# A change to a kernel

A Trainium2 kernel in raw Bass. Each change is traced through the code before it is run; then its result is given, and at the end why.

## The inputs

From the reference program:

~~~python
kernel_name = 'mk_adaln_d1_jaxref_r4_dd7f69'
_drawn_inputs = setup_inputs
def setup_inputs(seed: int=0):
    np.random.seed(seed)
    _w = jnp.asarray
    def _L0_attn_setup():
        import jax, jax.numpy as jnp
        import numpy as np
        BH = 32
        BW = 32
        key = jax.random.key(seed)
        k1, k2, k3, k4 = jax.random.split(key, 4)
        B, S, K, N = (2, 512, 1024, 1024)
        data = jax.random.normal(k1, (B, S, K), dtype=jnp.float32)
        weight = jax.random.normal(k2, (N, K), dtype=jnp.float32) * 0.02
        bias = jax.random.normal(k3, (N,), dtype=jnp.float32) * 0.02
        Nb, Kb = (N // BH, K // BW)
        block_on = jax.random.uniform(k4, (Nb, Kb)) < 0.3
        mask = jnp.repeat(jnp.repeat(block_on, BH, axis=0), BW, axis=1).astype(jnp.int32)
        return {'data': data, 'mask': mask, 'weight': weight, 'bias': bias}
    _L0_attn_in = _L0_attn_setup()
    def _L0_ffn_setup():
        import jax, jax.numpy as jnp
        import numpy as np
        D_MODEL = 1024
        D_FF = 2752
        def _dequant_matmul(x, w_int, s):
            w = w_int.astype(jnp.float32) * s
            return x @ w.T
        key = jax.random.key(seed)
        ks = jax.random.split(key, 7)
        x = jax.random.normal(ks[0], (4, 512, D_MODEL), dtype=jnp.float32)
        gate_w = jax.random.randint(ks[1], (D_FF, D_MODEL), -128, 128, dtype=jnp.int32)
        up_w = jax.random.randint(ks[2], (D_FF, D_MODEL), -128, 128, dtype=jnp.int32)
        down_w = jax.random.randint(ks[3], (D_MODEL, D_FF), -128, 128, dtype=jnp.int32)
        gate_s = jax.random.uniform(ks[4], (D_FF, 1), dtype=jnp.float32) * 0.01
        up_s = jax.random.uniform(ks[5], (D_FF, 1), dtype=jnp.float32) * 0.01
        down_s = jax.random.uniform(ks[6], (D_MODEL, 1), dtype=jnp.float32) * 0.01
        return {'x': x, 'gate_w': gate_w, 'gate_s': gate_s, 'up_w': up_w, 'up_s': up_s, 'down_w': down_w, 'down_s': down_s}
    _L0_ffn_in = _L0_ffn_setup()
    _L0_c = _w((lambda *s: np.random.randn(*s).astype(np.float32) * 0.05)(1, 1024))
    _L0_wmod = _w((lambda *s: np.random.randn(*s).astype(np.float32) * 0.05)(1024, 6 * 1024) * 1024 ** (-0.5))
    _d = {'L0_attn_data': _L0_attn_in['data'], 'L0_attn_mask': _L0_attn_in['mask'], 'L0_attn_weight': _L0_attn_in['weight'], 'L0_attn_bias': _L0_attn_in['bias'], 'L0_ffn_gate_w': _L0_ffn_in['gate_w'], 'L0_ffn_gate_s': _L0_ffn_in['gate_s'], 'L0_ffn_up_w': _L0_ffn_in['up_w'], 'L0_ffn_up_s': _L0_ffn_in['up_s'], 'L0_ffn_down_w': _L0_ffn_in['down_w'], 'L0_ffn_down_s': _L0_ffn_in['down_s'], 'L0_c': _L0_c, 'L0_wmod': _L0_wmod}
    _x0 = _d['L0_attn_data']
    _d['L0_attn_data'] = jax.random.normal(jax.random.fold_in(jax.random.key(seed), 1), (1, 2048, 1024), dtype=_x0.dtype)
    del _x0
    return _d
def setup_inputs(seed=0):
    import zlib
    import numpy as np
    out = dict(_drawn_inputs(seed))
    spreads = {}
    factors = {'L0_attn_bias': 7.937}
    for name, (base, spread) in spreads.items():
        noise = np.random.default_rng([zlib.crc32(name.encode()), seed]).standard_normal(out[name].shape)
        drawn = base * np.exp(spread * noise) if base else spread * noise
        out[name] = jnp.asarray(drawn.astype(out[name].dtype))
    for name, factor in factors.items():
        out[name] = (out[name] * factor).astype(out[name].dtype)
    return out
~~~

## The kernel

This version passes the check below. Parts that the changes do not touch are left out, as marked.

~~~python
from contextlib import ExitStack
import concourse.bass as bass
from concourse import mybir
F32 = mybir.dt.float32
F16 = mybir.dt.float16
I32 = mybir.dt.int32
ALU = mybir.AluOpType
ACT = mybir.ActivationFunctionType
AXX = mybir.AxisListType.X
P = 128
EPS = 1e-5
GATE_FLOOR = 0.25
def adaln_kernel(nc, data, mask, weight, bias, gate_w, gate_s, up_w, up_s, down_w, down_s, c_in, wmod, out):
    T, D = data.shape[1], data.shape[2]
# ... lines 15 to 17 left out
    KT = D // P
    KA = D // A
    NT = T // P
    H = 512
# ... lines 22 to 24 left out
    assert FL == P // 2 and FT % 2 == 1 and D == 2 * H and KA == KT * Q and NT == 16 and FT == 21
# ... lines 26 to 29 left out
    LAST = NT - 1
    NBLK = 2
    NJ = 4
    NC = 7
# ... lines 34 to 38 left out
    W11, W21, WT3, W22, WT1, WT2, WT4 = range(NC)
# ... lines 40 to 43 left out
    x1_d = nc.dram_tensor("x1_scratch", (NT, P, D), F32).ap()
# ... lines 45 to 50 left out
    wl_d = nc.dram_tensor("down_left_scratch", (P, 2, 3, H), F16).ap()
# ... lines 52 to 58 left out
    with ExitStack() as ctx:
        ctx.enter_context(nc.allow_non_contiguous_dma(reason="the scales of the weights, once, 22 KB"))
        def sem(name):
            return ctx.enter_context(nc.semaphore(name))
        small = ctx.enter_context(nc.sbuf_tensor("small", [P, SMALL], F32))
        ident = ctx.enter_context(nc.sbuf_tensor("ident", [P, P], F32))[:, :]
# ... lines 65 to 145 left out
        QL = 4 * (NT // 2) - 1
        HQ = H // 2
        O_H2 = [0, O_X + 3 * SLICE_W]
        O_WD = {W11: HB, W21: HB + SLICE_W, WT2: O_STG, WT1: O_SLICE, WT3: O_X, W22: O_X + SLICE_W, WT4: O_X + 2 * SLICE_W}
# ... lines 150 to 153 left out
        O_WL = O_WC + SLOT_B
        wl = at(O_WL, 2 * 6 * H, F16).rearrange("p (c k d) -> p c k d", c=2, k=3)
# ... lines 156 to 181 left out
        def cols(n):
            used[0] += n
            assert used[0] <= SMALL
            return small[:, used[0] - n:used[0]]
        NF = FT + 1
        cvec = cols(KT)
        csil = cols(KT)
        colm = cols(4 * KT)
        sgs = cols(NF)
        sus = cols(NF)
        mag = cols(NF)
        bnst = [cols(12) for _ in range(2)]
        mv = [[cols(2)] * 6, [cols(2) for _ in range(6)]]
        ve = [cols(1) for _ in range(2)]
        rstd = [[cols(1)] * 6, [cols(1) for _ in range(6)]]
        mhalf = cols(1)
        eps = cols(1)
        one = cols(1)
        two = cols(1)
        share = cols(1)
        bmx = cols(4)
        bma = cols(4)
        bdiag = cols(4)
        brow = cols(1)
        b1, g1, p1, s1, i1, b2, u2, p2, s2, i2 = (cols(1) for _ in range(10))
        pA = ctx.enter_context(nc.psum_tensor("pA", [P, 4, H], F32))
# ... lines 208 to 215 stand in the diff
        turned_low = [pA[:, 1, :], pA[:, 3, :], pB[:, 0, :], pB[:, 1, :]]
        def turned_at(u):
            return (turned if u < KT else turned_low)[u % 4]
        def move_rows(u):
            half, r = u % 2, TURNS[u // 2]
            return (wT[:, 4 * half:4 * half + 4, P * r:P * (r + 1)], turned_at(u).rearrange("p (c n) -> p c n", n=P))
        rowp = [pB[:, 2:4, :].rearrange("p h n -> p (h n)"), pB[:, 2:4, :].rearrange("p h n -> p (h n)")]
        bank = [pA[:, k, :] for k in range(4)] + [pB[:, k, :] for k in range(4)]
        run_bank, one_bank, five_bank = [bank[0], bank[3]], [bank[1], bank[4]], [bank[2], bank[5]]
        tail_bank = [bank[6], bank[7]]
        drun, done_, dfive = (bank[6], bank[7]), (bank[0], bank[1]), (bank[2], bank[3])
        consts_set = sem("consts_set")
        c_loaded = sem("c_loaded")
        silu_c_done = sem("silu_c_done")
        scales_loaded = sem("scales_loaded")
        bias_loaded = sem("bias_loaded")
        down_s_loaded = sem("down_s_loaded")
        piece_loaded = [sem(f"piece_loaded{m}") for m in range(10)]
        row_summed = sem("row_summed")
        row_copied = sem("row_copied")
        evacuated = sem("evacuated")
        dve_summed = sem("dve_summed")
        acc_used = sem("acc_used")
        cols2_copied = sem("cols2_copied")
        slice_loaded = [sem(f"slice_loaded{k}") for k in range(2)]
        slice_summed = sem("slice_summed")
        bounds_turned = sem("bounds_turned")
        bounds_max = sem("bounds_max")
        bma_copied = sem("bma_copied")
# ... lines 245 to 257 left out
        bounds_in = sem("bounds_in")
        bounds_out = sem("bounds_out")
# ... lines 260 to 271 left out
        pair_free = sem("pair_free")
# ... lines 273 to 303 left out
        tail_ready = sem("tail_ready")
        tail_stored = sem("tail_stored")
        wd_loaded = [sem(f"wd_loaded{m}") for m in range(NC)]
        wl_loaded = sem("wl_loaded")
# ... lines 308 to 322 left out
        GROUPS = [(c, b) for b in range(2) for c in range(SK)]
        GROUPS += [(c, b) for c in range(SK, FT - SK) for b in range(2)]
        GROUPS += [(c, b) for b in range(2) for c in range(FT - SK, FT)]
        NG = len(GROUPS)
        TAIL_BEFORE = {GROUPS.index((FT - 1, 0)): 0, NG - 2: 1}
# ... lines 328 to 337 left out
        for k in range(NG):
# ... lines 339 to 356 left out
        dn_index = {u: n for n, u in enumerate(w for w in range(NUNIT) if UNITS[w][0] in ("dn", "dnl"))}
        TAIL_UNIT = [k[0] for k in UNITS].index("tail")
        def down_stores(n):
            return sum(0 if kind == "dn" and d < 4 else 2 if f == 2 else 1 for kind, d, f in DOWN[:n])
        OUTS = {"even": (A11, S3), "odd": (A12, A22, S1, S2, S4), "plain": (A12, A22)}
        STORES = {A11: (out_even, even_stored), A12: (out_a, a_stored), S1: (out_s12, s12_stored), S4: (out_s4, s4_stored)}
        HOME = {A11: A11, S3: A11, A12: A12, A22: A12, S1: S1, S2: S1, S4: S4}
        def kind_of(g):
            c = GROUPS[g][0]
            return "plain" if c == FT - 1 else ("even", "odd")[c % 2]
        def outs_until(g, m):
            return sum(len(OUTS[kind_of(i)]) for i in range(g)) + OUTS[kind_of(g)].index(m) + 1
        def stores_before(g, home, blk=None):
            return sum(1 + (kind_of(i) == "plain") for i in range(g)
                       if home in OUTS[kind_of(i)] and blk in (None, GROUPS[i][1]))
        def groups_before(g, kind):
            return sum(1 for i in range(g) if kind_of(i) == kind)
        def partner(g):
            c, b = GROUPS[g]
            return GROUPS.index((c - 1, b))
        def value_of(g, m):
            b = GROUPS[g][1]
            if m in (S3, S4):
                return gate[1]
            if m == A11:
                return keep[b][0]
# ... lines 383 to 391 stand in the diff
            return t % 2
        def place(t):
            return t if t < 6 else t % 2
        def x1_of(t):
            return x1_late[t - 2] if 2 <= t < 6 else x1[t % 2]
        def hf_of(r):
            return hf_late if r in (2, 3) else hf
        def tb_of(r):
            return tb_late if r in (2, 3) else tb
        def wait_summed(eng, m):
            n = SUMMED.index(m) + 1
            eng.wait_ge(dve_summed, n + sum(1 for k in SUMMED[:n] if 6 <= k < 10))
        def mask_rows(eng, r, masked):
            w = wst[r].rearrange("p (b i) -> p b i", i=Q)
            bits = msum[:, NB * r:NB * (r + 1)].rearrange("p (b o) -> p b o", o=1).to_broadcast([P, NB, Q])
            eng.tensor_tensor(w, w, bits, ALU.mult).then_inc(masked, 1)
        def combos_of(t):
            j = t // 2
            return bc0[j] if j < NJ else bc1[j - NJ] if j - NJ >= 2 else stage
        def stored_pair(q):
            b, j = q // NJ, q % NJ
            return NJ * b + (PLACE[j] if b else j)
        last_five = [bank[2][:, 0:H // 2], bank[4][:, H // 2:H]]
        def store_outs(sp, g, home):
            c, b = GROUPS[g]
            buf, stored = STORES[home]
# ... lines 418 to 427 left out
        def store_tail(sp, blk, half):
            sp.wait_ge(tail_ready, 2 * blk + half + 1)
# ... lines 430 to 438 left out
        def _(sp):
            def load_x(t):
                sp.dma_start(xt[par(t)], x_v[t]).then_inc(x_loaded[par(t)], 16)
            def load_piece(m):
                if m in (4, 6):
                    sp.wait_ge(row_summed, m // 2 - 1)
                elif m == 5:
                    wait_summed(sp, 1)
                elif m == 7:
                    sp.wait_ge(row_summed, 3)
                elif m == 8:
                    sp.wait_ge(mask_summed, KT)
                elif m == 9:
# ... lines 452 to 454 left out
            def load_unit(u):
# ... lines 456 to 459 left out
                for a in range(A):
# ... lines 461 to 463 left out
                    elif kind == "tail":
# ... lines 465 to 467 left out
                    elif kind == "dn":
# ... lines 469 to 495 left out
            sp.dma_start(gab, bias.rearrange("(o n) -> o n", o=1).to_broadcast([P, D])).then_inc(bias_loaded, 16)
# ... lines 497 to 503 left out
            for t in range(1, NT + 1):
                if t <= LAST - 3:
# ... lines 506 to 514 left out
            sp.wait_ge(attn_done, NT)
# ... lines 516 to 519 left out
            def wait_h2_stored(blk):
                for home, (_, stored) in STORES.items():
                    sp.wait_ge(stored, 16 * stores_before(last_of_blk[blk] + 1, home))
                sp.wait_ge(tail_stored, 32 * (blk + 1))
            def load_h2(q):
                if q >= 2:
                    sp.wait_ge(down_done, down_count(q - 2, 3))
                sp.dma_start(h2i[q % 2].rearrange("p i m s t -> p (i m s t)"), h2_d[stored_pair(q)])\
                  .then_inc(h2_loaded[q % 2], 16)
                sp.dma_start(hli[q % 2].rearrange("p h s t -> p (h s t)"),
                             hl_d[stored_pair(q)].rearrange("p h s t -> p (h s t)")).then_inc(h2_loaded[q % 2], 16)
            def load_wd(m):
                sp.dma_start(at(O_WD[m], SLICE_W, F16), wd_d[:, m].rearrange("p q i d -> p (q i d)")).then_inc(wd_loaded[m], 16)
            def load_x1(e):
                if e >= 4:
                    sp.wait_ge(res_stored[e % 4], 16 * (e // 4))
                n, h = result_at(e)
                sp.dma_start(io[e % 4], x1_d[n, :, h * H:(h + 1) * H]).then_inc(x1_loaded[e % 4], 16)
            group_of = {u: g for g, us in turned_in.items() for u in us}
            for g in range(NG + 1):
                k = g - SLICE_GROUP + 1
                if 2 <= k < KT:
                    sp.wait_ge(slice_summed, k - 1)
                    sp.dma_start(gb_slice[k % 2], mod_v[:, k, 5 * D:6 * D]).then_inc(slice_loaded[k % 2], 16)
                elif k == KT:
                    sp.wait_ge(slice_summed, KT - 1)
                    sp.dma_start(down_s_row, down_s.rearrange("n o -> o n").to_broadcast([P, D])).then_inc(down_s_loaded, 16)
# ... lines 547 to 552 stand in the diff
                if g:
                    store_outs(sp, g - 1, A11 if kind_of(g - 1) == "even" else A12)
                if g and kind_of(g - 1) == "odd":
                    store_outs(sp, g - 1, S1)
                for u in loads[1:]:
                    load_unit(u)
                if g and kind_of(g - 1) == "odd":
                    store_outs(sp, g - 1, S4)
                if g == SLICE_GROUP - 1:
                    sp.wait_ge(lo_ready, NT)
                    sp.wait_ge(hi_ready, NT)
                    for k in range(2):
                        sp.dma_start(gb_slice[k % 2], mod_v[:, k, 5 * D:6 * D]).then_inc(slice_loaded[k % 2], 16)
                if g == last_of_blk[0] + 1:
                    sp.wait_ge(p3_done, last_of_blk[0] + 1)
                    sp.wait_ge(tail_done, 2)
                    sp.wait_ge(unit_cast, NUNIT)
                    wait_h2_stored(0)
                    load_h2(0)
                    sp.wait_ge(down_stored, 16 * down_stores(NDN))
# ... lines 573 to 581 stand in the diff
                    for k in range(2):
                        sp.wait_ge(x1_stored[k], 16 * (NT - 4) // 2)
                    sp.wait_ge(x1_late_stored, 16 * 4)
                    for e in range(4):
                        load_x1(e)
            wait_h2_stored(1)
            load_h2(1)
            for e in range(QL + 1):
                n, h = result_at(e)
                if e == QL:
                    for part in range(2):
                        cs = slice(HQ * part, HQ * (part + 1))
                        sp.wait_ge(res_ready, e + 1 + part)
                        sp.dma_start(out_v[n, :, H * h + HQ * part:H * h + HQ * (part + 1)], io[e % 4][:, cs])\
                          .then_inc(last_stored, 16)
                    break
                sp.wait_ge(res_ready, e + 1)
                sp.dma_start(out_v[n, :, h * H:(h + 1) * H], io[e % 4]).then_inc(res_stored[e % 4], 16)
                if e + 4 <= QL:
                    load_x1(e + 4)
                if e % 4 == 3 and e // 4 + 2 < NT // 2:
                    load_h2(e // 4 + 2)
            for k in range(4):
                sp.wait_ge(res_stored[k], 16 * ((QL + 1) // 4) - (16 if k == QL % 4 else 0))
            sp.wait_ge(last_stored, 32)
        @block.gpsimd
        def _(pool):
            pool.memset(small[:, :], 0.0).then_inc(consts_set, 1)
            pool.memset(ident, 0.0).then_inc(consts_set, 1)
            pool.memset(blk1, 0.0).then_inc(consts_set, 1)
            pool.wait_ge(consts_set, 3)
            pool.affine_select(out=ident, in_=ident, compare_op=ALU.not_equal, fill=1.0, base=0,
# ... lines 614 to 619 left out
            for v, value in ((mhalf, -0.5), (eps, EPS), (one, 1.0), (two, 2.0), (share, 1.0 / P)):
# ... lines 621 to 674 left out
            for t in range(NT + 1):
                if 6 <= t <= LAST - 2:
# ... lines 677 to 686 left out
                if t in SUMS_AT:
                    sums(SUMS_AT[t])
                if t <= LAST:
                    rstd_of(1, t)
                if t <= LAST:
                    pool.wait_ge(x1_ready, t + 1)
                if t <= LAST - 2:
                    add_bias(t + 2)
                if t <= LAST:
# ... lines 696 to 709 left out
            def combine_down(u):
# ... lines 711 to 713 left out
                if kind == "dnl":
                    pool.tensor_tensor(dlast[:, D:D + H], dlast[:, 0:H], dlast[:, H:D], ALU.subtract).then_inc(down_combined, 1)
                    pool.wait_ge(down_combined, 1)
                    pool.dma_start(wl_d[:, 1].rearrange("p k d -> p (k d)"), dlast).then_inc(down_stored, 16)
# ... lines 718 to 720 left out
                pool.tensor_tensor(w[:, WT1], w[:, WT3], w[:, W11], ALU.subtract).then_inc(down_combined, 1)
                pool.wait_ge(down_combined, n + 1)
                pool.tensor_tensor(w[:, WT3], w[:, W22], w[:, WT3], ALU.subtract).then_inc(down_combined, 1)
                pool.tensor_tensor(w[:, WT2], w[:, W22], w[:, WT1], ALU.subtract).then_inc(down_combined, 1)
# ... lines 725 to 731 left out
                if f == 2:
                    pool.dma_start(wl_d[:, 0, :, P * (d - 4):P * (d - 3)], dleft).then_inc(down_stored, 16)
# ... lines 734 to 736 left out
            pool.wait_ge(lo_ready, LAST - 1)
            pair_sums(2)
            for g in range(NG + 1):
                if g == 1:
                    sums(LAST)
# ... lines 742 to 747 left out
                if g < NG:
# ... lines 749 to 752 left out
        def _(act):
# ... lines 754 to 776 left out
            def evacuate(t):
                act.wait_ge(attn_done, t + 1)
                act.activation(x1[t], pA[:, 2 * t:2 * t + 2, :].rearrange("p h n -> p (h n)"), ACT.Copy)\
# ... lines 780 to 789 left out
            def second_input(r):
                act.wait_ge(t_done[1], r + 1)
                if r in (4, 5):
                    act.wait_ge(lo_ready, 2)
                elif r >= 6:
                    act.wait_ge(lo_ready, r if r % 2 == 0 else r - 1)
                shift_scale(hf_of(r)[par(r)].rearrange("p (c t) -> p c t", c=KT), z2T_c, 1).then_inc(hf_ready, 1)
            def hi_part(r):
                dst = combos_of(r)
                hf0, hf1 = hf_of(r)
                if r == 8:
                    act.wait_ge(z_done[1], 6)
                    act.wait_ge(x1_late_stored, 16 * 4)
                if r % 2 == 0:
                    act.wait_ge(hf_ready, r + 1)
                    if r in (10, 12):
                        act.wait_ge(stage_stored, 16 * (r - 8) // 2)
                    if r == 14:
                        act.wait_ge(attn_done, NT)
                    act.activation(dst[:, B11:B21 + 1, 0], hf0.rearrange("p (m e) -> p m e", m=2), ACT.Copy)\
                       .then_inc(hi_ready, 1)
                else:
                    act.wait_ge(sums_ready, 4 * (r // 2) + 4)
                    act.activation(dst[:, T1:B22 + 1, 0], hf1.rearrange("p (m e) -> p m e", m=2), ACT.Copy)
                    act.activation(dst[:, T3:T2 + 1, 0], tb_of(r).rearrange("p (m e) -> p m e", m=2), ACT.Copy)
                    act.activation(dst[:, T4, 0], hf0[:, H:2 * H], ACT.Copy).then_inc(hi_ready, 1)
            def cast_unit(u):
                kind, c, g = UNITS[u]
                act.wait_ge(unit_turned, u + 1)
                if kind == "gu":
                    if c == NWC - 1 and g == 0:
                        for k in range(2):
                            act.wait_ge(x1_stored[k], 16 * (NT - 4) // 2)
                        act.wait_ge(z_done[1], NT)
                    if c >= NWC and g == 0:
                        act.wait_ge(p3_done, last_group_of(c - NWC) + 1)
                    dst = wc[c % NWC][:, (A11, S3)[g]:(A11, S3)[g] + 2]
                    act.activation(dst.rearrange("p m c f -> p (m c f)"), trn_of(u), ACT.Copy).then_inc(unit_cast, 1)
                elif kind == "tail":
                    act.wait_ge(p3_done, last_group_of(c - NWC) + 1)
                    act.activation(wc[c % NWC][:, 0:2].rearrange("p m c f -> p (m c f)"), trn_of(u), ACT.Copy)\
                       .then_inc(unit_cast, 1)
                elif kind == "dn":
                    act.wait_ge(down_stored, 16 * down_stores(dn_index[u]))
                    n, far = F_SIZE[g], int(c >= 4)
                    src = trn_of(u)[:, 0:n * P].rearrange("p (c d) -> p c d", d=P)
                    if n % 2:
                        act.activation(dleft[:, far], src[:, n - 1], ACT.Copy)
                    src = trn_of(u)[:, 0:n // 2 * 2 * P].rearrange("p (i o d) -> p o i d", o=2, d=P)
                    act.activation(dcast[:, 2 * far:2 * far + 2, 0:n // 2], src, ACT.Copy)\
                       .then_inc(unit_cast, 1)
                else:
                    act.wait_ge(gb_ready, 1)
                    act.activation(dlast[0:FL, 0:D], trn_of(u)[0:FL, :], ACT.Copy)
                    act.activation(dlast[FL:P, 0:D], trn_of(u)[FL:P, :], ACT.Copy, scale=1.0 / LO).then_inc(unit_cast, 1)
            evacuate(0)
            turn_out(2)
            evacuate(1)
# ... lines 848 to 853 stand in the diff
                    hi_part(t - 3)
                if t == 5:
# ... lines 856 to 874 stand in the diff
                    second_input(t - 2)
                if 9 <= t < 9 + EARLY:
                    cast_unit(t - 9)
            def take(dst, src):
                return act.activation(dst, src, ACT.Copy)
            def hi_of(g, m):
                kind = kind_of(g)
                if m in (S1, S2, S4):
                    act.wait_ge(s_ready, 3 * groups_before(g, "odd") + (S1, S2, S4).index(m) + 1)
                elif m == S3:
                    act.wait_ge(s3_ready, groups_before(g, "even") + 1)
                else:
                    act.wait_ge((prod1_ready, prod2_ready)[m == A22], g + 1)
                home = HOME[m]
                buf, stored = STORES[home]
                if stores_before(g, home):
                    act.wait_ge(stored, 16 * stores_before(g, home))
                if m == S4 and g < SK:
                    act.wait_ge(lo_ready, NT)
                k = [x for x in ORDER if HOME[x] == home].index(m)
                act.activation(buf[:, k, 0], value_of(g, m).rearrange("p (j t) -> p j t", j=NJ), ACT.Copy,
                               scale=1.0 / LO).then_inc(h2_hi, 1)
            def silu_of(g, half):
                c, _ = GROUPS[g]
                act.wait_ge((gate1_ready, gate2_ready)[half], g + 1)
                act.activation(gate[half], gate[half], ACT.Silu, scale=sgs[:, c:c + 1])\
                   .then_inc((silu1_ready, silu2_ready)[half], 1)
            def tail_of(blk, half):
# ... lines 903 to 905 left out
                if n:
                    act.wait_ge(tail_ready, n)
# ... lines 908 to 914 left out
            act.wait_ge(z_done[0], NT)
            act.wait_ge(xg_ready, NT)
            for g in range(NG + 1):
# ... lines 918 to 922 left out
                if g < NG:
# ... lines 924 to 928 left out
                    if g == 0:
                        hi_part(LAST - 2)
                if g == 2:
                    hi_part(LAST)
                if g:
                    silu_of(g - 1, 1)
                if g < NG:
# ... lines 936 to 940 left out
                if g == 1:
                    second_input(LAST)
# ... lines 943 to 945 left out
                if g < NG:
# ... lines 947 to 949 left out
                    if g == 0:
                        second_input(LAST - 1)
                        hi_part(LAST - 1)
# ... lines 953 to 958 left out
                if g < NG:
# ... lines 960 to 962 left out
            for q in range(NT // 2):
# ... lines 964 to 969 left out
        def _(pe):
            def transpose(L, t):
                z, dst, taken = ((z1, z1T, hT1_ready), (z2, z2T, hf_ready))[L]
                zc = z.rearrange("p (c k) -> p c k", c=KT)
                pe.wait_ge(z_done[L], t + 1)
                if t >= 1:
                    pe.wait_ge(taken, t)
                for c in range(KT):
                    last = pe.transpose(dst[:, c // 4, (c % 4) * P:(c % 4 + 1) * P], zc[:, c], ident)
                last.then_inc(t_done[L], 1)
            def attend(t, h, ks=range(KT)):
                if h == 0 and ks[0] == 0:
                    pe.wait_ge(hT1_ready, t + 1)
                    if t in (2, 3):
                        pe.wait_ge(evacuated, t - 1)
                    elif t >= 4:
                        pe.wait_ge(pair_free, t - 3)
                for c in ks:
                    last = pe.matmul(pA[:, 2 * par(t) + h, :], hT1[par(t)][:, c, :], wT[:, c, h * H:(h + 1) * H],
                                     start=(c == 0), stop=(c == KT - 1))
                if h == 1 and c == KT - 1:
                    last.then_inc(attn_done, 1)
            def columns(v, dst):
                if v < 2:
                    pe.wait_ge(row_copied, 2 * v + 1)
                    if v == 0:
                        wait_summed(pe, 1)
                else:
                    for h in range(2):
                        wait_summed(pe, 2 * v + h)
                for c in range(KT):
                    rhs = share if 2 * v + c // 4 in ROWS else one
                    last = pe.matmul(dst[:, c:c + 1], acc[v][:, P * c:P * (c + 1)], rhs, start=True, stop=True)
                last.then_inc(acc_used, 1)
            def gate_row(v, dst):
# ... lines 1005 to 1009 left out
                for h in range(2):
                    last = pe.matmul(dst[:, h * H:(h + 1) * H], two.to_broadcast([P, P]), acc[v][:, h * H:(h + 1) * H],
# ... lines 1012 to 1019 left out
            def row_sum(k, ts=range(KT)):
# ... lines 1021 to 1024 left out
                for t in ts:
                    last = pe.matmul(rowsum[k], csil[:, t:t + 1].to_broadcast([P, P]), w[:, t],
# ... lines 1027 to 1029 left out
            def turn_rows(n):
# ... lines 1031 to 1035 left out
                for half in range(2):
# ... lines 1037 to 1039 left out
                    elif u in (10, 11):
                        pe.wait_ge(hT1_ready, 2)
                    elif u >= 12:
                        pe.wait_ge(wT_ready, u - 7)
                    for c in range(4):
                        d = 4 * half + c
                        last = pe.transpose(turned_at(u)[:, P * c:P * (c + 1)], wst[r][:, P * d:P * (d + 1)], ident)
# ... lines 1047 to 1049 left out
            pe.wait_ge(silu_c_done, 1)
            row_sum(0)
            columns(0, colp[:, 0:KT])
            row_sum(1)
            row_sum(2, range(0, 5))
            mask_total_of(0)
            row_sum(2, range(5, KT))
            columns(1, colp[:, KT:2 * KT])
            for n in range(4):
                turn_rows(n)
            transpose(0, 1)
            pe.wait_ge(wT_by_dve, 4)
            pe.wait_ge(wT_ready, 4)
            attend(0, 0, range(0, 3))
            mask_total_of(1)
            attend(0, 0, range(3, KT))
            turn_rows(4)
            for n in range(5, KT):
                attend(1, 0, range(2 * n - 10, 2 * n - 8))
                turn_rows(n)
            attend(1, 0, range(6, KT))
            pe.wait_ge(wT_ready, 2 * KT - 4)
            attend(0, 1)
            pe.wait_ge(mask_bits, 2)
            pe.wait_ge(cols1_ready, 2)
            gate_row(2, rowp[0])
            transpose(0, 2)
# ... lines 1077 to 1106 stand in the diff
                n = len(terms)
                for i, (m, mv_) in enumerate(terms):
                    for c in range(KT // 2):
                        for s in range(2):
                            begin = first and i == 0 and c == 0 and s == 0
                            last = pe.matmul(ps, w[:, m, c], bc[b][:, mv_, s, c], start=begin,
                                             stop=(i == n - 1 and c == KT // 2 - 1 and s == 1), skip_group_check=True)
                last.then_inc(done, 1)
            def third(g):
                c, b = GROUPS[g]
                pe.wait_ge(up2_ready, g + 1)
                product(five_bank[g % 2], b, wc[c % NWC], [(S4, B22)], False, p3_done)
            def tail(blk):
                pe.wait_ge(unit_cast, TAIL_UNIT + 1)
                w = wc[FT % NWC]
                if blk:
                    pe.wait_ge(tail_ready, 2)
                product(tail_bank[0], blk, w, [(0, B11), (1, B21)], True, tail_done)
                product(tail_bank[1], blk, w, [(0, B11), (0, T1), (1, B22)], True, tail_done)
            for g in range(NG):
                c, b = GROUPS[g]
                k, w = g % 2, wc[c % NWC]
                if g in TAIL_BEFORE:
                    tail(TAIL_BEFORE[g])
                pe.wait_ge(pair_ready, c + 1)
                if g == 0:
                    pe.wait_ge(lo_ready, 2 * NJ)
                    pe.wait_ge(hi_ready, 2 * NJ)
                    pe.wait_ge(pair_free, LAST - 2)
                if g == 1:
                    pe.wait_ge(pair_free, NT - 2)
                    pe.wait_ge(hT1_ready, NT)
                if g == SK:
                    pe.wait_ge(bc1_loaded, 32)
                    pe.wait_ge(lo_ready, NT)
                    pe.wait_ge(hi_ready, NT)
# ... lines 1143 to 1147 left out
                if g == 1:
                    transpose(1, LAST)
# ... lines 1150 to 1154 left out
                if g == 0:
                    pe.wait_ge(pair_free, NT - 2)
# ... lines 1157 to 1163 left out
                if g == SLICE_GROUP + KT + 1:
                    pe.wait_ge(hf_ready, NT)
                    gate_row(5, rowp[1])
            third(NG - 1)
            def down_product(q, banks, am, bm, first=True, left=None, last=True):
# ... lines 1169 to 1174 left out
                if left is not None:
                    tile, k = left
                    pe.matmul(banks[0], hl[:, tile, 0], wl[:, 0, k], start=False, stop=False, skip_group_check=True)
                    pe.matmul(banks[1], hl[:, tile, 1], wl[:, 0, k], start=False, stop=last, skip_group_check=True)
                    mm = pe.matmul(banks[0], hl[:, tile, 2], wl[:, 1, k], start=False, stop=last, skip_group_check=True)
                mm.then_inc(down_done, 1)
            def last_fifth(q):
                h = h2i[q % 2]
                am = ORDER.index(S1)
                for i in range(NPR):
                    pe.matmul(dfive[1], h[:, i, am, 1], wd[WT1][:, i], start=(i == 0), stop=False, skip_group_check=True)
                for part in range(2):
                    for i in range(NPR):
                        mm = pe.matmul(last_five[part], h[:, i, am, 0], wd[WT1][:, i, 2 * part:2 * part + 2],
                                       start=(i == 0), stop=False, skip_group_check=True)
                mm.then_inc(down_done, 1)
            def last_product(q):
# ... lines 1192 to 1195 left out
                pe.matmul(dfive[1], hl[:, 0, 1], wl[:, 0, 1], start=False, stop=True, skip_group_check=True)\
                  .then_inc(down_done, 1)
                for part in range(2):
# ... lines 1199 to 1202 left out
                    for s, c in ((0, 0), (2, 1)):
                        mm = pe.matmul(last_five[part], hl[:, 0, s], wl[:, c, 1, cs], start=False, stop=(c == 1),
                                       skip_group_check=True)
                    mm.then_inc(down_done, 1)
            NQ = NT // 2
            for q in range(NQ):
                if q == 0:
                    pe.wait_ge(tail_ready, 4)
# ... lines 1211 to 1216 left out
                if q == 0:
                    pe.wait_ge(gate1_ready, NG)
                    pe.wait_ge(up1_ready, NG)
                    pe.wait_ge(wd_loaded[W21], 16)
                    pe.wait_ge(wl_loaded, 16)
# ... lines 1222 to 1228 left out
                if q == 0:
                    pe.wait_ge(gate2_ready, NG)
                    pe.wait_ge(wd_loaded[WT1], 16)
                else:
                    pe.wait_ge(read_out, 4 * q)
                if q < NQ - 1:
                    down_product(q, dfive, S1, WT1)
# ... lines 1236 to 1253 left out
        def _(dve):
# ... lines 1255 to 1265 left out
            def normalise(L, t):
                z, src = ((z1, xt[par(t)]), (z2, x1_of(t)))[L]
                dve.wait_ge(rstd_done[L], t + 1)
                if t >= 1:
                    dve.wait_ge(t_done[L], t)
                if L:
                    z = z.rearrange("p (c a i) -> p a c i", c=KT, a=A)
                    src = src.rearrange("p (a c i) -> p a c i", c=KT, a=A)
                dve.tensor_scalar(z, src, mv[L][place(t)][:, 0:1], rstd[L][place(t)], ALU.subtract, ALU.mult).then_inc(z_done[L], 1)
# ... lines 1275 to 1277 left out
            def norm1(t):
                stats1(t)
                normalise(0, t)
# ... lines 1281 to 1285 left out
            def residual(t):
# ... lines 1287 to 1291 left out
                ps = pA[:, 2 * par(t):2 * par(t) + 2, :].rearrange("p h n -> p (h n)")
                dve.tensor_tensor(x1_of(t), ps, ga, ALU.mult).then_inc(pair_free, 1)
                dve.wait_ge(pair_free, t - 1)
# ... lines 1295 to 1299 left out
            def turn_unit(u):
# ... lines 1301 to 1304 left out
                if kind in ("gu", "tail"):
                    if u == EARLY + 1:
                        dve.wait_ge(t_done[0], NT)
                        dve.wait_ge(x1_stored[1], 16 * (NT - 4) // 2)
                        dve.wait_ge(z_done[1], NT)
                    dve.transpose(trn_of(u).rearrange("p (c b i) -> p c b i", c=KT, b=A),
                                  s.rearrange("p (b c i) -> p c b i", b=A, c=KT)).then_inc(unit_turned, 1)
                elif kind == "dn":
# ... lines 1313 to 1317 left out
            def lo_part(r):
                dst = combos_of(r)
                hf0, hf1 = hf_of(r)
                dve.wait_ge(hi_ready, r + 1)
                if r % 2 == 0:
                    dve.tensor_tensor(dst[:, B11:B21 + 1, 1], hf0.rearrange("p (m e) -> p m e", m=2),
                                      dst[:, B11:B21 + 1, 0], ALU.subtract).then_inc(lo_ready, 1)
                else:
                    dve.tensor_tensor(dst[:, T1:B22 + 1, 1], hf1.rearrange("p (m e) -> p m e", m=2),
                                      dst[:, T1:B22 + 1, 0], ALU.subtract)
                    dve.tensor_tensor(dst[:, T3:T2 + 1, 1], tb_of(r).rearrange("p (m e) -> p m e", m=2),
                                      dst[:, T3:T2 + 1, 0], ALU.subtract)
                    dve.tensor_tensor(dst[:, T4, 1], hf0[:, H:2 * H], dst[:, T4, 0], ALU.subtract)\
                       .then_inc(lo_ready, 1)
# ... lines 1332 to 1393 left out
            def bound_of(k, v):
                m = mag[:, 0:v.shape[1]]
                link(dve.scalar_tensor_tensor(out=m, in0=v, scalar=-1.0, in1=v, op0=ALU.mult, op1=ALU.max))
                dve.tensor_reduce(bmx[:, k:k + 1], m, AXX, ALU.max).then_inc(bounds_in, 1)
                dve.wait_ge(bounds_in, (k + 2) % 4 + 1)
            def cols2():
                dve.wait_ge(acc_used, 5)
                link(dve.tensor_copy(s_b, colp2[:, 0:KT]))
                dve.tensor_scalar(one_cb, colp2[:, KT:2 * KT], 1.0, None, ALU.add).then_inc(cols2_copied, 1)
# ... lines 1403 to 1405 left out
            def maxima():
                dve.wait_ge(bounds_turned, 1)
                dve.tensor_reduce(brow[0:4], boundT[0:4, :], AXX, ALU.max).then_inc(bounds_max, 1)
                dve.wait_ge(bounds_max, 1)
                dve.tensor_scalar(bdiag[0:4], ident[0:4, 0:4], brow[0:4], None, ALU.mult).then_inc(bounds_max, 1)
            def scales():
                dve.wait_ge(bounds_out, 1)
                dve.tensor_copy(bma, boundp).then_inc(bma_copied, 1)
                dve.wait_ge(bma_copied, 1)
# ... lines 1415 to 1436 left out
                    dve.wait_ge(slice_summed, k)
                    dve.scalar_tensor_tensor(out=gbs, in0=gb_slice[k % 2], scalar=csil[:, k:k + 1], in1=gbs,
                                             op0=ALU.mult, op1=ALU.add).then_inc(slice_summed, 1)
            def gate_b():
                dve.wait_ge(acc_used, 6)
                clamp_gate(gbs, gb_sign, rowp[1])
                dve.wait_ge(down_s_loaded, 16)
                dve.scalar_tensor_tensor(out=gbs, in0=gbs, scalar=i2, in1=down_s_row,
                                         op0=ALU.mult, op1=ALU.mult).then_inc(gb_ready, 1)
            stats1(3)
            gate_a()
            normalise(0, 3)
            residual_of_evacuated(0)
            sum_half(3, 0)
            normalise(1, 0)
            residual_of_evacuated(1)
            stats1(4)
            dve.wait_ge(scales_loaded, 16 * 2 * (A + 1))
            bound_of(2, sgs)
            bound_of(3, sus)
            sum_half(3, 1)
            normalise(0, 4)
            residual(2)
            stats1(5)
            sum_half(4, 0)
            normalise(0, 5)
# ... lines 1463 to 1470 stand in the diff
            maxima()
            normalise(0, 7)
            scales()
            residual(5)
# ... lines 1475 to 1482 stand in the diff
                if 11 <= t <= LAST:
                    lo_part(t - 3)
                if t <= LAST - 2:
# ... lines 1486 to 1497 stand in the diff
                return dve.tensor_tensor(dst, ps, snap, ALU.add)
            def times(g, half):
                c, b = GROUPS[g]
                dst = up[half]
                if kind_of(g) == "even":
                    dst = keep[b][half]
                    earlier = [i for i in range(g) if kind_of(i) == "odd" and GROUPS[i][1] == b]
                    if earlier:
                        dve.wait_ge(h2_lo, outs_until(earlier[-1], S4))
                    elif b:
                        dve.wait_ge(t_done[1], NT)
                dve.wait_ge((silu1_ready, silu2_ready)[half], g + 1)
                dve.wait_ge((up1_ready, up2_ready)[half], g + 1)
                dve.scalar_tensor_tensor(out=dst, in0=up[half], scalar=sus[:, c:c + 1], in1=gate[half],
                                         op0=ALU.mult, op1=ALU.mult).then_inc((prod1_ready, prod2_ready)[half], 1)
            def lo_of(g, m):
                dve.wait_ge(h2_hi, outs_until(g, m))
                buf = STORES[HOME[m]][0]
                k = [x for x in ORDER if HOME[x] == HOME[m]].index(m)
                dve.scalar_tensor_tensor(out=buf[:, k, 1], in0=buf[:, k, 0], scalar=-LO,
                                         in1=value_of(g, m).rearrange("p (j t) -> p j t", j=NJ),
                                         op0=ALU.mult, op1=ALU.add).then_inc(h2_lo, 1)
            def wait_read(g, half):
                if kind_of(g - 1) == "even":
                    dve.wait_ge((prod1_ready, prod2_ready)[half], g)
                    return
# ... lines 1524 to 1526 left out
            def tail_of(blk, half):
# ... lines 1528 to 1534 left out
                dve.scalar_tensor_tensor(out=tail_out[half][up_h], in0=tail_out[half][up_h], scalar=-LO, in1=ps[up_h],
                                         op0=ALU.mult, op1=ALU.add).then_inc(tail_ready, 1)
            for g in range(NG + 1):
# ... lines 1538 to 1551 left out
                if g < NG:
# ... lines 1553 to 1557 left out
                if g == 0:
                    normalise(1, LAST)
                    lo_part(LAST - 2)
                if g == 1:
                    lo_part(LAST - 1)
                if g == 2:
                    lo_part(LAST)
# ... lines 1565 to 1571 left out
                if g and g < NG:
# ... lines 1573 to 1578 left out
                if g < NG:
# ... lines 1580 to 1586 left out
                if g < NG:
# ... lines 1588 to 1593 left out
                same = g and g < NG and kind == "odd" and kind_of(g) == "even" and GROUPS[g][1] == GROUPS[g - 1][1]
                if same:
                    lo_of(g - 1, outs[4])
                if g < NG:
# ... lines 1598 to 1603 left out
                if g and g < NG:
# ... lines 1605 to 1655 left out
            for q in range(NT // 2):
# ... lines 1657 to 1662 left out
                if q < NT // 2 - 1:
# ... lines 1664 to 1683 left out
~~~

## The check

Each version is built for the chip and then run in the instruction-level simulator with its race detector on. The run must end, and the outputs must be finite and agree with the reference within bounds. A version can fail by a data race, a semaphore race, a deadlock, NaN or inf, wrong values, a read of memory that it has not written, or a refusal by the build. The simulator fills memory that was never written with NaN and refuses most reads of bytes that still belong to an earlier tile. The race detector takes semaphore waits and drains, with what follows from them, as order. Queue order serves between TensorE's matmuls and transposes, except in the row-tile case below; on another engine it does not order a compute instruction's write after an earlier compute instruction's read, whatever the distance. It also counts as data races, when nothing orders them, two engines on one PSUM bank and 32-partition quadrant, reads included; two matmuls from different row tiles of one tiling mode into one bank and quadrant; and two Pool instructions in which different Q7 cores both read or both write the same 16 partitions, the cores being counted from each operand's start partition. A wait on an engine's compute instruction covers its earlier compute instructions. Most reads of SBUF or PSUM bytes last written under another tensor's name are refused, padding included.

## Change 1, to the kernel above

~~~diff
--- before.py
+++ after.py
@@ -208,8 +208,8 @@
         pB = ctx.enter_context(nc.psum_tensor("pB", [P, 4, H], F32))
         z1T, z2T = pB[:, 0:2, :], pB[:, 2:4, :]
         colp = pB[:, 2, 0:2 * KT]
-        colp2 = pA[:, 0, 0:2 * KT]
-        boundT, boundp = pA[:, 0, P:2 * P], pA[:, 0, 3 * P:3 * P + 4]
+        colp2 = pA[:, 1, 0:2 * KT]
+        boundT, boundp = pA[:, 1, P:2 * P], pA[:, 1, 3 * P:3 * P + 4]
         sump = [pB[:, 3, 4 * NB * g:4 * NB * (g + 1)] for g in range(2)]
         rowsum = [pA[:, 0, :], pA[:, 2, :], pA[:, 1, :]]
         turned = [pA[:, 1, :], pA[:, 3, :], pA[:, 0, :], pA[:, 2, :]]
@@ -383,9 +383,9 @@
             if m in (S1, S2):
                 return keep[b][m == S1]
             return up[m == A22]
-        MID = {3: 0, 6: 1, 7: 3, 8: 5, 9: 6, **{t: t - 2 for t in range(10, NT + 1)}}
-        END = {6: 2, 7: 4, 9: 7}
-        SUMS_AT = {6: 1, 7: 3, 8: 5, 10: 7, **{t: t - 2 for t in range(11, LAST + 1, 2)}}
+        MID = {3: 0, 7: 2, 8: 4, 9: 6, **{t: t - 2 for t in range(10, NT + 1)}}
+        END = {6: 1, 7: 3, 8: 5, 9: 7}
+        SUMS_AT = {7: 1, 8: 3, 9: 5, 10: 7, **{t: t - 2 for t in range(11, LAST + 1, 2)}}
         NCONST = 13
         block = ctx.enter_context(nc.Block())
         def par(t):
@@ -547,6 +547,9 @@
                 if g in TAIL_BEFORE:
                     for half in range(2):
                         store_tail(sp, TAIL_BEFORE[g], half)
+                if g == NG - 1:
+                    sp.dma_start(wl.rearrange("p c k d -> p (c k d)"), wl_d.rearrange("p c k d -> p (c k d)")).then_inc(wl_loaded, 16)
+                    load_wd(WT1)
                 loads = [u for u in range(EARLY + 2, NUNIT) if g < NG and group_of[u - 2] == g]
                 for u in loads[:1]:
                     load_unit(u)
@@ -573,9 +576,6 @@
                     for m in (W11, W21, WT2):
                         load_wd(m)
                 if g == NG - 1:
-                    sp.wait_ge(tail_ready, 4)
-                    load_wd(WT1)
-                    sp.dma_start(wl.rearrange("p c k d -> p (c k d)"), wl_d.rearrange("p c k d -> p (c k d)")).then_inc(wl_loaded, 16)
                     sp.wait_ge(p3_done, NG)
                     for m in (WT3, WT4, W22):
                         load_wd(m)
@@ -848,6 +848,8 @@
             for t in range(2, NT + 1):
                 if 11 <= t <= LAST and t != 13:
                     hi_part(t - 3)
+                if t in (7, 8, 9, 10):
+                    second_input(2 * t - 13)
                 if t <= LAST - 1:
                     turn_out(t + 1)
                 if t == 13:
@@ -856,19 +858,10 @@
                     act.wait_ge(cols2_ready, 2)
                     second_input(0)
                     hi_part(0)
-                if t in (6, 7):
-                    r = 2 * t - 11
-                    second_input(r)
-                    second_input(r + 1)
-                    hi_part(r)
-                    hi_part(r + 1)
-                if t == 8:
-                    second_input(5)
-                    hi_part(5)
-                if t == 9:
-                    second_input(6)
-                    hi_part(6)
-                    second_input(7)
+                if t in (7, 8, 9):
+                    second_input(2 * t - 12)
+                    hi_part(2 * t - 13)
+                    hi_part(2 * t - 12)
                 if t == 10:
                     hi_part(7)
                 if 10 <= t <= LAST:
@@ -1077,30 +1070,30 @@
             attend(1, 1)
             for t in range(2, NT + 1):
                 if t == 6:
-                    pe.wait_ge(bma_copied, 1)
-                if t <= LAST:
+                    attend(t, 0, range(0, 4))
+                    pe.wait_ge(bounds_in, 4)
+                    pe.transpose(boundT[0:4, :], bmx, ident).then_inc(bounds_turned, 1)
+                    attend(t, 0, range(4, 6))
+                    pe.wait_ge(bounds_max, 2)
+                    pe.matmul(boundp, one[0:4].to_broadcast([4, P]), bdiag[0:4], start=True, stop=True)\
+                      .then_inc(bounds_out, 1)
+                    attend(t, 0, range(6, KT))
+                elif t <= LAST:
                     attend(t, 0)
-                if t == 5:
-                    pe.wait_ge(pair_free, 3)
-                    for v in (3, 4):
-                        columns(v, colp2[:, KT * (v - 3):KT * (v - 2)])
                 if t <= LAST - 1:
                     transpose(0, t + 1)
                 if t == 3:
                     pe.wait_ge(ga_ready, 1)
                 if t in MID:
                     transpose(1, MID[t])
+                if t == 6:
+                    pe.wait_ge(bma_copied, 1)
+                if t <= LAST:
+                    attend(t, 1)
                 if t == 5:
-                    attend(t, 1, range(0, 4))
-                    pe.wait_ge(bounds_in, 4)
-                    pe.transpose(boundT[0:4, :], bmx, ident).then_inc(bounds_turned, 1)
-                    attend(t, 1, range(4, 6))
-                    pe.wait_ge(bounds_max, 2)
-                    pe.matmul(boundp, one[0:4].to_broadcast([4, P]), bdiag[0:4], start=True, stop=True)\
-                      .then_inc(bounds_out, 1)
-                    attend(t, 1, range(6, KT))
-                elif t <= LAST:
-                    attend(t, 1)
+                    pe.wait_ge(pair_free, 3)
+                    for v in (3, 4):
+                        columns(v, colp2[:, KT * (v - 3):KT * (v - 2)])
                 if t in END:
                     transpose(1, END[t])
             def product(ps, b, w, terms, first, done):
@@ -1463,8 +1456,8 @@
             normalise(1, 1)
             residual(3)
             stats1(6)
+            normalise(0, 6)
             sum_half(4, 1)
-            normalise(0, 6)
             residual(4)
             cols2()
             stats1(7)
@@ -1475,8 +1468,11 @@
             for t in range(6, NT + 1):
                 if t <= LAST - 2:
                     stats1(t + 2)
-                if t in (6, 7, 8):
-                    lo_part(2 * t - 12)
+                if t == 7:
+                    lo_part(0)
+                if t in (8, 9):
+                    lo_part(2 * t - 15)
+                    lo_part(2 * t - 14)
                 if t == 10:
                     lo_part(6)
                     lo_part(7)
@@ -1486,12 +1482,14 @@
                     normalise(0, t + 2)
                 if t in MID and t > 3 and t <= LAST:
                     normalise(1, MID[t] + 1)
+                if t == 8:
+                    normalise(1, END[t] + 1)
                 if t <= LAST:
                     residual(t)
-                if t in END:
+                if t == 9:
+                    lo_part(5)
+                if t in END and t != 8:
                     normalise(1, END[t] + 1)
-                if t in (6, 7, 8):
-                    lo_part(2 * t - 11)
                 if 9 <= t < 9 + EARLY:
                     turn_unit(t - 9)
             def hi_plus(dst, ps, snap):
~~~

### Trace

1. The diff, in order.
 - `colp2`, `boundT`, `boundp` move from `pA[:, 0]` (bank 0) to `pA[:, 1]` (bank 1).
 - - [2nd-layer tables] `MID`, `END`, `SUMS_AT` are re-timed for tiles 1 to 5 of the second layer.
 - SP: the `wl` and `load_wd(WT1)` loads move ahead of `loads` at g == NG-1. The `tail_ready >= 4` wait that preceded them goes.
 - ACT: `second_input` and `hi_part` for r = 1..7 are re-timed over t = 7..10.
 - PE: `columns(3,4)` moves after `attend(5, 1)`. The bounds turn moves into `attend(6, 0)`, and the wait on `bma_copied` goes before `attend(6, 1)`.
 - DVE: `normalise(0, 6)` precedes `sum_half(4, 1)`; `lo_part` 0..5 and `normalise(1, ..)` are re-timed.

2. PSUM bank 1. `attend(t, h)` writes `pA[:, 2*par(t)+h]`, and the visible end of `par` is `return t % 2`. Even t uses banks 0 and 1, odd t banks 2 and 3. Does `colp2` in bank 1 meet tile 4's result? `columns(3..4)` comes at t=5, after `pe.wait_ge(pair_free, 3)`. In `residual(t)`, `pair_free` rises once per tile from t=2: residual(2) gives 1, residual(3) gives 2, residual(4) gives 3. So tile 4's pair, banks 0 and 1, has been read by then. The old placement had the same wait, ahead of `attend(5,1)`.

3. Next user of bank 1: `attend(6, 1)`. `attend(6, 0)` waits `pair_free >= 3` and writes bank 0 only. While bank 0 is being written, DVE reads bank 1 in `cols2`, `maxima` and `scales`: different banks. Before `attend(6,1)`, PE waits `bma_copied >= 1`. The increment sits on `dve.tensor_copy(bma, boundp)`, the last DVE read of bank 1, after `cols2` and `maxima` in DVE order; a wait on an engine's compute instruction covers its earlier compute instructions. Could PE's `transpose(boundT)` write bank 1 while `cols2` reads `colp2`? PE waits `bounds_in >= 4` first. `bound_of(2, sgs)` and `bound_of(3, sus)` are early, but `bound_of(0..1)` lie in left-out lines; `bounds_in` waits by `(k + 2) % 4 + 1` put k=2,3 at 1,2 and k=0,1 at 3,4. Bounds 0 and 1 concern b1-type columns, in the neighbourhood of `cols2` and after it, since they need `one_cb` and `s_b`. Then the fourth increment follows `cols2`'s reads. In the old code the same pair shared bank 0, with the same waits.

4. Deadlock over the bounds: PE at t=6 waits `bounds_in 4`. DVE must run `residual(4)`, `cols2`, `stats1(7)`, and the hidden bound calls before `maxima`. `cols2` waits `acc_used >= 5`, raised by `columns(4)` at the end of t=5's attend. Before that, `residual(4)` needs attention 4 done, finished. `normalise(0, 6)` waits `t_done[0] >= 6`: transposes of 0..5, where `transpose(0,5)` is at t=4. `sum_half(4,1)` precedes `cols2` and feeds `columns(4)`. PE at t=5 issues `attend(5,0)`, `transpose(0,6)` (needs `z_done[0] >= 7`, from `normalise(0,6)`), `attend(5,1)`, then waits `pair_free 3` and summed. No circle: normalise(0,6) now precedes sum_half(4,1) and neither needs the other.

5. At t=6, PE: `attend(6,0)` needs `hT1_ready >= 7`, from ACT `turn_out` of tile 6. ACT at t=5 does `turn_out(6)`, before its t==5 block waiting `cols2_ready 2`. Good. Then bounds: `bounds_max >= 2` from `maxima`. Then `transpose(0,7)` needs `z_done[0] >= 8`, from `normalise(0,7)`, which follows `maxima` and waits `t_done[0] >= 7`, tile 6, done at t=5. `scales` waits `bounds_out 1`, issued before transpose(0,7). `MID` lacks 6 now. `bma_copied` comes from `scales` after `bounds_out`. Then `attend(6,1)`; `END[6] = 1`: `transpose(1,1)` waits `z_done[1] >= 2` and `taken = hf_ready >= 1`. `normalise(1,1)` is early on DVE, but waits `t_done[1] >= 1`: MID[3] at t=3. Fine. `hf_ready 1` is `second_input(0)` at ACT t=5, which waits `cols2_ready 2`, after `cols2`. Fine. `residual(5)` sits after `scales` and needs `attn_done` 6, done.

6. The second-layer chain by turn:

   PE: t=6 END tr1; t=7 MID tr2, END tr3; t=8 MID tr4, END tr5; t=9 MID tr6, END tr7; t=10 MID tr8. Order 0..8, each once.

   DVE normalise(1, ·): 0, 1 early. At t=6: `END[6]+1 = 2`. t=7: MID[7]+1 = 3 after normalise(0,9), END[7]+1 = 4 at the end. t=8: MID 5, then END[8]+1 = 6 before `residual(8)`. t=9: MID 7, END 8. t=10: 9. In order, once each.

   ACT second_input: t=7: 2*7-13 = 1, then 2; t=8: 3, 4; t=9: 5, 6; t=10: 7. In order. hi_part: t=7: 1, 2; t=8: 3, 4; t=9: 5, 6; t=10: 7.

   DVE lo: t=7: 0; t=8: 1, 2; t=9: 3, 4, then 5; t=10: 6, 7. In order.

7. Cycles at t=7. ACT: second_input(1) waits `t_done[1] >= 2`: PE END at t=6. It then runs turn_out(8), which needs PE `transpose(0,8)` at t=7. second_input(2) needs tr2, PE t=7 MID, needing `normalise(1,2)` from DVE t=6 end and `hf_ready >= 2`, ACT's second_input(1), before. `normalise(1,2)` waits `t_done[1] >= 2`; PE END at t=6 after `attend(6,1)`, and DVE reaches it after `residual(6)`. PE t=6 END needs nothing of DVE past normalise(1,1). Closed.
   DVE t=7: stats1(9), `lo_part(0)` waits `hi_ready 1` (ACT t=5), normalise(0,9) waits `t_done[0] >= 9`, PE t=7's transpose(0,8), which needs z_done 9 from DVE t=6. normalise(1,3) waits `t_done[1] >= 3` (tr2, PE t=7). residual(7) needs attend(7,1), after tr2. normalise(1,4) waits t_done[1] 4: tr3, needing hf_ready 3 = second_input(2), ACT t=7, which waits only tr2. Closed.

8. `hi_part` at t=7. hi_part(1) waits `sums_ready >= 4*(0)+4 = 4`, from Pool `sums(1)` at `SUMS_AT[7] = 1`; its printed inputs are hf of r=0,1 and hf_ready 2. Pool at t=7 runs sums before `rstd_of(1,7)`. hi_part(2) waits `hf_ready 3`, met. hi_part(3) at ACT t=8 needs `sums_ready` 8: SUMS_AT[8] = 3, needing hf_ready 4: second_input(3) at the head of ACT t=8, waiting tr3 of PE t=7. Pool at t=8 then goes on to rstd_of(1,8), for which DVE residual(8) is awaited through `x1_ready`. DVE at t=8: stats1(10), lo_part(1) waits hi_ready 2, lo_part(2) waits hi_ready 3, both in ACT t=7. ACT at t=7 needs Pool sums(1) at t=7; Pool's t=6 awaits `x1_ready >= 7`, DVE residual(6), done. Closed.

9. t=8: normalise(1,6) before residual(8) waits `rstd_done[1] >= 7` (Pool t=6) and `t_done[1] >= 6`: tr5. On PE tr5 is END at t=8, after `attend(8,1)`, with no dependence on residual(8): attend(8) waits `pair_free >= 5`, residual(6). But tr5 needs `hf_ready >= 5`, second_input(4), ACT t=8, waiting tr4 (PE MID t=8) after turn_out(9), which needs transpose(0,9), earlier on PE. hf 4 requires `lo_ready >= 2` for r=4,5. lo_part(1) at DVE t=8 is before, and gives 2. tr5's z_done[1] >= 6 from normalise(1,5), DVE t=8 MID, earlier, waiting t_done[1] 5, tr4; tr4 needs hf_ready 4, second_input(3). Closed.

10. t=9: ACT second_input(5) waits tr5 and lo_ready 2: fine. second_input(6) waits `lo_ready >= 6`! r=6 is even, so n = 6: lo_part(0..5). DVE at t=9: lo_part(3), lo_part(4) wait hi_ready 5 (ACT t=8). normalise(0,11), normalise(1,7), residual(9), then lo_part(5) waits `hi_ready >= 6`, hi_part(5). On ACT, hi_part(2*9-13 = 5) is issued after second_input(6) in `if t in (7, 8, 9)`. So ACT sits at second_input(6) waiting for `lo_ready 6`, and DVE sits at lo_part(5) waiting for `hi_ready 6`, raised only behind ACT's wait. Is every `lo_ready` increment counted? Each lo_part adds one, on both branches.

11. Could something else raise `lo_ready` or `hi_ready`? The old code ran, at t=8, second_input(5), hi_part(5), then at t=9 second_input(6), so hi_part(5) stood before the wait: consistent with one increment per part. Other uses agree: `lo_ready >= NT` means all 16 parts, `lo_ready, 2 * NJ` eight. The middle lines of `second_input` print fully: r=6 falls in `elif r >= 6`, giving `r if r % 2 == 0`. So n = 6, needing six of lo 0..5. Before lo_part(5) only five exist. The circle is real, independent of timing.

12. Rest briefly. The SP reorder drops `tail_ready 4` before writing `wl` and `O_WD[WT1] = O_SLICE`; whether the store waits in `store_tail` replace it rests partly on left-out layout. It comes later than t=9, so it cannot be met first.

13. The forecast is a hang: ACT at `second_input(6)` and DVE at `lo_part(5)` each await the other in turn t=9, on every schedule.

Verdict before the run: it deadlocks (chance of passing: 4 in 100).

### Result

The version deadlocked.

~~~text
DeadlockException: Deadlock detected!
simulate(): machine quiescent with 38 timeline(s) still parked — deadlock:
  core 0 I-1058: parked on SemWait { wait: SyncWait { sync_type: semaphore, id: 162, ant_name: Some("mv_done0"), wait_mode: sem_ge_imm, wait_value: Some(13), wait_reg: None }, receive_overhead_ns: 35 }
  core 0 I-146: parked on SemWait { wait: SyncWait { sync_type: semaphore, id: 189, ant_name: Some("unit_turned"), wait_mode: sem_ge_imm, wait_value: Some(1), wait_reg: None }, receive_overhead_ns: 0 }
  core 0 I-1815: parked on SemWait { wait: SyncWait { sync_type: semaphore, id: 184, ant_name: Some("lo_ready"), wait_mode: sem_ge_imm, wait_value: Some(6), wait_reg: None }, receive_overhead_ns: 8 }
[cut]
~~~

## Trying a fix

Step 10 found this fault. The message's I-1815, parked on `lo_ready` >= 6, is `second_input(6)`, whose count r is 6; `lo_part(5)` owes the sixth increment but waits for `hi_part(5)` behind it. A repair must issue `hi_part(5)` first, keeping the wait that protects `hf0`.

~~~diff
--- before.py
+++ after.py
@@ -860,6 +860,6 @@
                     hi_part(0)
                 if t in (7, 8, 9):
+                    hi_part(2 * t - 13)
                     second_input(2 * t - 12)
-                    hi_part(2 * t - 13)
                     hi_part(2 * t - 12)
                 if t == 10:
~~~

`hi_part(5)` needs `sums_ready` 12 from `sums(5)`, whose input `second_input(5)` heads the same turn. `lo_part(5)` then raises `lo_ready` to 6 and `second_input(6)` goes on. Turns 7 and 8 also swap; their sums need only inputs already issued, so no circle is seen. SP's dropped `tail_ready` wait is covered by `store_tail` at NG - 2. Left-out waits in `sums`, or a race that the hang hid, remain the risk. Chance of passing: 85 in 100.

The patched version passed the check.

The run confirms that no circle is left and the results agree; the patched version was not run on a chip. The patch cures the fault, but the run did not test turns 7 and 8 alone. There `second_input(2)` and `second_input(4)` now follow `hi_part(1)` and `hi_part(3)`, more order than needed, which gives up the chance to issue them before `sums(1)` and `sums(3)` are ready. What those sums need was partly a guess, as the body of `sums` is left out.

## Why change 1 failed

Each wait for a count needs every increment up to it to come from calls that neither stand behind the waiting engine's own wait nor wait, directly or through other engines, for a call that does. The rule comes from the code's semaphore counts. Before the change, `hi_part(5)` stood at t = 8 and `second_input(6)` at t = 9, so the order was safe.

A chip would hang too (not run): the Trainium skill's page on debugging hangs names unsatisfiable semaphore waits as a cause.

The trace in hindsight. The forecast of a hang was right; steps 10 and 11 decided it, and both hold.

One sentence of step 7 is false: it says that PE's END at t = 6 needs nothing of DVE past `normalise(1,1)`. PE first waits there on `normalise(0, 7)`, through `transpose(0, 7)`, and on `bma_copied` from `scales`, and both stand later on DVE. They precede DVE's loop over t, so step 7 still closes. Step 8 speaks of printed inputs of `sums(1)`, but the body of `sums` is left out; and the printed `x1_ready` wait on Pool stands after `rstd_of(1, t)`, not ahead of it. The circle of step 10 rests on neither.

Steps 3 and 4 rested on left-out lines for `bound_of(0..1)`. `par`, of which step 2 names only the visible end, is printed whole: its `def` line stands in the diff. Step 12 left open the removed `tail_ready` wait. The printed `store_tail` waits for the same count of 4 at g = NG-2, before the moved loads. The patch leaves those SP lines alone and the patched version passed, so the simulator accepts them, which settles nothing about the chip. The patched version also keeps the move to bank 1 of steps 2 and 3, and the re-timed turns of steps 4 to 9, except that ACT's `second_input(2)`, `second_input(4)` and `second_input(6)` now follow `hi_part(1)`, `hi_part(3)` and `hi_part(5)`.

To carry over. When calls are re-timed between two engines that feed each other by counting semaphores, evaluate each wait value at every index, including branches that begin at a threshold such as `r >= 6`, and check that no increment it needs depends on a call issued later on the waiting engine.
